# A change to a kernel

A Trainium2 kernel in Tile. Each change is traced through the code before it is run; then its result is given, and at the end why.

## The inputs

From the reference program:

~~~python
kernel_name = 'mk_gnn_resnorm_d4_gnn_r8_2e389d'
~~~

The reference program's inputs, by name, type and shape:

~~~text
x: float32 [12500, 32]
src: int32 [200000]
dst: int32 [200000]
edge_attr_10: float32 [200000, 10]
edge_attr_3: float32 [200000, 3]
edge_attr_5: float32 [200000, 5]
edge_weight: float32 [200000]
edge_weight1: float32 [200000, 1]
L0_gnn_W: float32 [6, 8, 8]
L1_gnn_lambda_max: float32 [1]
L1_gnn_cheb_W: float32 [96, 32]
L1_gnn_cheb_b: float32 [32]
L1_gnn_gat_W_src: float32 [32, 32]
L1_gnn_gat_b_src: float32 [32]
L1_gnn_gat_W_dst: float32 [32, 32]
L1_gnn_gat_b_dst: float32 [32]
L1_gnn_gat_attn: float32 [1, 32]
L2_gnn_W1: float32 [10, 16]
L2_gnn_W2: float32 [16, 896]
~~~

## The kernel

This version passes the check below. Parts that the changes do not touch are left out, as marked.

~~~python
import math
from contextlib import ExitStack, nullcontext
from types import SimpleNamespace
import concourse.bass as bass
import concourse.tile as tile
from concourse import mybir
from concourse.bass import ds
from concourse.masks import make_identity
from concourse._compat import with_exitstack
F32 = mybir.dt.float32
I32 = mybir.dt.int32
I16 = mybir.dt.int16
# ... lines 13 to 15 left out
AX = mybir.AxisListType
# ... lines 17 to 20 left out
P = 128
N, E, D, M = 12500, 200000, 32, 8
NB = -(-N // P)
NP = NB * P
TAIL = N - (NB - 1) * P
U, GT = 4, 4
C = U * GT
NTICK = -(-E // (C * P))
NT = NTICK * C
NG = NTICK * GT
EP = NT * P
W = 2
NBW = NB + W
ST, DC, CH, PITCH, BF = 68, 6144, 3072, 13, 46
# ... lines 35 to 43 left out
class Graph:
    def __init__(self, ctx, tc, a):
# ... lines 46 to 67 left out
        with tc.tile_pool(name="pre", bufs=1) as pre, \
                tc.tile_pool(name="preps", bufs=2, space=PSUM) as pps:
# ... lines 70 to 76 left out
            nc.vector.tensor_reduce(mn[:, 0, :], blk, AX.X, ALU.min)
            nc.vector.tensor_reduce(mn[:, 1, :], blk, AX.X, ALU.max)
            K = NG // 4
            mm = pre.tile([K, 8], F32, name="mm")
            for k in range(2):
                for c in range(4):
                    t = pps.tile([K, P], F32, name="t")
                    nc.tensor.transpose(t, mn[:, k, c * K:(c + 1) * K], self.ident)
                    nc.vector.tensor_reduce(mm[:, k * 4 + c:k * 4 + c + 1], t, AX.X,
# ... lines 86 to 88 left out
            for k, o in ((0, self.b0), (1, span)):
                bc = pps.tile([P, NG], F32, name="bc")
                for c in range(4):
                    nc.tensor.matmul(bc[:, c * K:(c + 1) * K],
                                     mm[:, k * 4 + c:k * 4 + c + 1].to_broadcast([K, P]),
# ... lines 94 to 96 left out
            nc.vector.tensor_reduce(widest, span, AX.X, ALU.max)
# ... lines 98 to 103 left out
    def over_edges(self, name, gathers, tiles, body, engines=(DVE,), before=None, dt=F32, unroll=2,
# ... lines 105 to 109 left out
        with tc.tile_pool(name=f"{name}_pipe", bufs=1) as pool, \
                tc.tile_pool(name=f"{name}_oh", bufs=ohbufs) as ohp, tc.For_i(0, self.rounds, 1):
# ... lines 112 to 118 left out
            def gather(pipe, s, idx):
# ... lines 120 to 125 left out
                got = [g]
                for k, (shape, source) in enumerate(tiles):
                    t = pipe.intermediate_tile(shape, source(0).dtype, name=f"in{k}")
                    nc.sync.dma_start(t, source(s))
                    got.append(t)
                return tuple(got)
            def compute(pipe, s, got):
                g, *rest = got if isinstance(got, tuple) else (got,)
# ... lines 134 to 139 left out
            tc.For_i_pipelined([load, gather, compute], 0, NTICK, 1, pool=pool, unroll=unroll,
                               staged_num_bufs=bufs)
    def begin(self, b, before=None):
        nc = self.nc
        nc.vector.tensor_copy(self.bi, b[0:1, :])
        nc.vector.scalar_tensor_tensor(
            self.rel, b[:, :, None].to_broadcast([P, NG, U]), -float(P), self.dstf,
# ... lines 147 to 149 left out
    def straight_on(self, name, table, tiles, steps, order, before=None, bufs=2):
        nc, tc, a = self.nc, self.tc, self.a
        with tc.tile_pool(name=f"{name}_ix", bufs=1) as one, \
                tc.tile_pool(name=f"{name}_rows", bufs=2) as rows:
# ... lines 154 to 157 left out
            for t in range(NTICK + len(steps)):
                for k in order:
                    if 0 <= t - 1 - k < NTICK:
                        state[t - 1 - k] = steps[k](t - 1 - k, *state[t - 1 - k])
                if t >= NTICK:
                    continue
                g = rows.tile([P, C, table.shape[1]], table.dtype, name="g", bufs=bufs)
# ... lines 165 to 168 left out
                got = [g]
                for k, (shape, source, n) in enumerate(tiles):
                    i = rows.tile(shape, source(0).dtype, name=f"in{k}", bufs=n)
                    nc.sync.dma_start(i, source(t))
                    got.append(i)
                state[t] = got
    def block(self, k, after=(), engines=(DVE,)):
# ... lines 176 to 185 left out
    def add_to_nodes(self, psum, acc, b, oh, feat, width):
        nc = self.nc
        ps = psum.tile([P, W, width], F32, name="ps")
        for h in range(W):
            for u in range(U):
                nc.tensor.matmul(ps[:, h, :], oh[:, u, h * P:(h + 1) * P], feat(u),
                                 start=(u == 0), stop=(u == U - 1))
        to = acc[:, ds(b, W), 0:width]
        return nc.vector.tensor_tensor(to, to, ps, op=ALU.add)
class Counts:
    def __init__(self, ctx, tc, a, gr, dram):
        self.nc, self.tc, self.a, self.gr = tc.nc, tc, a, gr
        self.matrix = dram.tile([NP, 1 << PITCH], BF16, name="matrix")
        self.keyrow = dram.tile([NTICK, C * P], F32, name="keyrow")
# ... lines 200 to 202 left out
    def order(self, row16):
        nc, tc, a = self.nc, self.tc, self.a
        with tc.tile_pool(name="row", bufs=1) as rp, \
                tc.tile_pool(name="rowps", bufs=1, space=PSUM) as rps:
            dst = rp.tile([NTICK, C, P], I32, name="dst")
            nc.scalar.dma_start(dst.rearrange("s c e -> s (c e)"), a["dst_row"])
            src = rp.tile([NTICK, C, P], I32, name="src")
            nc.scalar.dma_start(src.rearrange("s c e -> s (c e)"), a["src_row"])
            r16 = rp.tile([NTICK, C * P], I16, name="r16")
            nc.vector.tensor_copy(r16, dst.rearrange("s c e -> s (c e)"))
            nc.scalar.dma_start(row16[:, :], r16)
            mn = rp.tile([NTICK, C], F32, name="mn")
            mx = rp.tile([NTICK, C], F32, name="mx")
            nc.vector.tensor_reduce(mn, dst, AX.X, ALU.min)
            nc.vector.tensor_reduce(mx, dst, AX.X, ALU.max)
            key = rp.tile([NTICK, C * P], I32, name="key")
            nc.vector.tensor_single_scalar(key, dst.rearrange("s c e -> s (c e)"), KEY - 1,
                                           op=ALU.bitwise_and)
            keyf = rp.tile([NTICK, C * P], F32, name="keyf")
# ... lines 222 to 224 left out
            nx = rp.tile([NTICK, 2 * C], F32, name="nx")
            nc.vector.memset(nx, 1.0e9)
            nc.vector.tensor_copy(nx[:, 0:C], mn)
            nc.sync.dma_start(nx[0:NTICK - 1, C:], mn[1:NTICK, :])
            mxn = rp.tile([NTICK, C], F32, name="mxn")
            nc.vector.memset(mxn, 0.0)
            nc.vector.tensor_copy(mxn[:, 0:C - 1], mx[:, 1:C])
            nc.scalar.dma_start(mxn[0:NTICK - 1, C - 1:C], mx[1:NTICK, 0:1])
            tick = rp.tile([NTICK, 1], F32, name="tick")
            nc.gpsimd.iota(tick, pattern=[[0, 1]], base=0, channel_multiplier=1,
                           allow_small_or_imprecise_dtypes=True)
            of = rp.tile([NTICK, 5], F32, name="of")
# ... lines 237 to 242 left out
            bad = rp.tile([NTICK, 6, C], F32, name="bad")
# ... lines 244 to 258 left out
            sums = rp.tile([NTICK, 1], F32, name="sums")
            nc.vector.tensor_reduce(sums, bad.rearrange("s k c -> s (k c)"), AX.X, ALU.add)
            one = rp.tile([NTICK, 1], F32, name="one")
            nc.vector.memset(one, 1.0)
            ps = rps.tile([1, 1], F32, name="ps")
            nc.tensor.matmul(ps, sums, one, start=True, stop=True)
            nc.vector.tensor_tensor(self.flag, self.gr.rounds_tile, ps, op=ALU.add)
# ... lines 266 to 271 left out
    def build(self):
        nc, tc, a, gr = self.nc, self.tc, self.a, self.gr
        T0, T1 = SA * C, ST * C
        with tc.tile_pool(name="cnt", bufs=1) as one, tc.tile_pool(name="cntw", bufs=2) as work, \
                tc.tile_pool(name="cntps", bufs=1, space=PSUM) as psum:
            val = one.tile([P, T1], BF16, name="val")
            nc.vector.memset(val, 0.0)
            with tc.If(self.simple() > 0):
# ... lines 280 to 287 left out
                at = one.tile([P, T1], I32, name="at")
                nc.vector.tensor_single_scalar(at, src, PITCH, op=ALU.logical_shift_left)
                nc.vector.tensor_tensor(at, at, dst, op=ALU.bitwise_or)
# ... lines 291 to 296 left out
                nc.vector.tensor_tensor(spare, spare, lane[:, :, None].to_broadcast([P, 16, KT]),
# ... lines 298 to 308 left out
                def place(eq, others, tiles, sp):
                    k = eq.shape[1]
                    nc.vector.tensor_tensor(eq[:, :, 0], eq[:, :, 0],
                                            wgtb[:, None, :].to_broadcast([P, k, P]), op=ALU.mult)
                    n = work.tile([P, k], F32, name=f"n{others}")
                    nc.vector.tensor_reduce(n, eq[:, :, 0:1 + others].rearrange("p k o e -> p k (o e)"),
                                            AX.X, ALU.add)
                    if others:
                        seen = work.tile([P, k], F32, name="seen")
                        nc.vector.tensor_reduce(seen, eq[:, :, 2], AX.X, ALU.add)
# ... lines 319 to 324 left out
                    nc.vector.tensor_tensor(to, tiles(at), sp, op=ALU.bitwise_xor)
# ... lines 326 to 335 left out
                for b in range((T1 - T0) // KT):
# ... lines 337 to 339 left out
                    nc.sync.dma_start(row[:, lo:hi].rearrange("p k e -> p (k e)"),
                                      keys[:, (t - 1 + lo) * P:(t - 1 + hi) * P]
                                      .to_broadcast([P, (hi - lo) * P]))
# ... lines 343 to 347 left out
                    for o, k in ((1, 0), (2, 1), (0, 2)):
                        nc.vector.tensor_tensor(eq[:, :, k], row[:, o:o + KT], key[:, t:t + KT, None]
                                                .to_broadcast([P, KT, P]), op=ALU.is_equal)
# ... lines 351 to 362 left out
                    nc.scalar.dma_start(row, self.keyrow.rearrange("s (c e) -> s c e", e=P)
                                        [0:SA, c, :][None].to_broadcast([P, SA, P]))
                    eq = work.tile([P, SA, 1, P], BF16, name="eqe")
                    nc.vector.tensor_tensor(eq[:, :, 0], row, key[:, c:T0:C, None]
                                            .to_broadcast([P, SA, P]), op=ALU.is_equal)
# ... lines 368 to 381 left out
            nc.vector.tensor_reduce(most[:, 0:1], val[:, 0:T0], AX.X, ALU.max)
            nc.vector.tensor_reduce(most[:, 1:2], val[:, T0:T1], AX.X, ALU.max)
            nc.vector.scalar_tensor_tensor(most[:, 0:1], most[:, 0:1], float(C), most[:, 1:2],
                                           op0=ALU.mult, op1=ALU.max)
            ps = psum.tile([1, P], F32, name="ps")
            nc.tensor.transpose(ps, most[:, 0:1], gr.ident)
            m = one.tile([1, 1], F32, name="m")
            nc.vector.tensor_reduce(m, ps, AX.X, ALU.max)
# ... lines 390 to 393 left out
def split3(nc, pool, name, y, shape, y3=None):
# ... lines 395 to 398 left out
    nc.scalar.copy(y3[:, :, 0, :], y)
    nc.vector.tensor_tensor(r, y, y3[:, :, 0, :], op=ALU.subtract)
    nc.scalar.copy(y3[:, :, 1, :], r)
    nc.vector.tensor_tensor(y3[:, :, 2, :], r, y3[:, :, 1, :], op=ALU.subtract)
    return y3
def layernorm(tc, x, add):
    nc = tc.nc
    with tc.tile_pool(name="ln", bufs=1) as pool:
# ... lines 407 to 411 left out
        nc.vector.tensor_reduce(m, y, AX.X, ALU.add)
        nc.vector.tensor_scalar(m, m, -1.0 / D, None, op0=ALU.mult)
        nc.vector.tensor_tensor(y, y, m[:, :, None].to_broadcast([P, NB, D]), op=ALU.add)
        nc.scalar.activation(sq, y, AF.Square)
        nc.vector.tensor_reduce(v, sq, AX.X, ALU.add)
# ... lines 417 to 419 left out
        nc.vector.tensor_tensor(x, y, v[:, :, None].to_broadcast([P, NB, D]), op=ALU.mult)
# ... lines 421 to 423 left out
    to = table.rearrange("(b p) d -> p b d", p=P)
# ... lines 425 to 428 left out
def kernel_body(ctx: ExitStack, tc: tile.TileContext, a: dict, out: bass.AP):
# ... lines 430 to 436 left out
    row16 = dram.tile([NTICK, C * P], I16, name="row16")
# ... lines 438 to 442 left out
    half = NB // 2
    for lo, hi in ((0, half), (half, NB - 1)):
# ... lines 445 to 449 left out
    with tc.tile_pool(name="l0a", bufs=1) as outer:
        acc = outer.tile([P, NB, D + 1], F32, name="acc")
        with tc.tile_pool(name="l0", bufs=1) as one, tc.tile_pool(name="l0w", bufs=2) as work:
# ... lines 453 to 459 left out
            with tc.tile_pool(name="l0ps", bufs=4, space=PSUM) as psum:
# ... lines 461 to 463 left out
                def body(s, gx, sh, block, onehot):
                    counts.clear(s, zero)
                    ft = work.tile([P, C, F0], F32, name="ft")
                    f0 = gx[:, :, 0:M]
                    f1 = gx[:, :, M:].rearrange("p c (m j) -> p c j m", j=3)
                    s1 = work.tile([P, C, 5], F32, name="s1")
                    nc.scalar.copy(s1[:, :, 0:3], sh[:, :, 1:4])
                    nc.scalar.copy(s1[:, :, 3:5], sh[:, :, 1:3])
                    fx = work.tile([P, C, 5, M], F32, name="fx")
                    nc.scalar.copy(fx[:, :, 0:3, :], f1)
                    nc.scalar.copy(fx[:, :, 3:5, :], f1[:, :, 0:2, :])
                    nc.gpsimd.memset(ft[:, :, F0 - 1:F0], 1.0)
                    def prod(o, p0, p1):
                        nc.vector.tensor_tensor(o, p0, p1, op=ALU.mult)
                    def cols(t, lo, n):
                        return t[:, :, lo:lo + n][:, :, :, None].to_broadcast([P, C, n, M])
                    def view(lo):
                        return ft[:, :, lo:lo + 3 * M].rearrange("p c (k m) -> p c k m", m=M)
                    prod(ft[:, :, 0:D], gx, sh[:, :, 0:1].to_broadcast([P, C, D]))
                    prod(view(32), f0[:, :, None, :].to_broadcast([P, C, 3, M]), cols(s1, 0, 3))
                    t3 = work.tile([P, C, M, 3], F32, name="t3")
                    prod(t3.rearrange("p c m j -> p c j m"), fx[:, :, 0:3, :], cols(s1, 0, 3))
                    nc.vector.tensor_reduce(ft[:, :, 56:64], t3, AX.X, ALU.add)
                    ta = work.tile([P, C, 3, M], F32, name="ta")
                    tb = work.tile([P, C, 3, M], F32, name="tb")
# ... lines 489 to 492 left out
                    for lo, step, k in ((1, 2, 1), (2, 4, 0), (5, 2, 3)):
                        nc.scalar.copy(a9[:, :, lo:lo + step + 1:step],
                                       sh[:, :, 4 + k:5 + k].to_broadcast([P, C, 2]))
                    nc.scalar.mul(a9[:, :, 4:5], sh[:, :, 6:7], 2 * S3)
                    for at, op in ((0, ALU.subtract), (8, ALU.add)):
                        nc.vector.scalar_tensor_tensor(a9[:, :, at:at + 1], sh[:, :, 6:7], -S3,
                                                       sh[:, :, 8:9], op0=ALU.mult, op1=op)
                    tc_ = work.tile([P, C, 3, M], F32, name="tc")
                    for j in range(3):
                        o = (ta, tb, tc_)[j]
                        prod(o, fx[:, :, j:j + 1, :].to_broadcast([P, C, 3, M]), cols(a9, 3 * j, 3))
                    nc.vector.tensor_tensor(ta, ta, tb, op=ALU.add)
                    nc.vector.tensor_tensor(view(88), ta, tc_, op=ALU.add)
                    for q in range(GT):
                        b, oh = block(q), onehot(q)
                        ps = psum.tile([F0, W * P], F32, name="psT")
                        for u in range(U):
                            nc.tensor.matmul(ps, ft[:, q * U + u, :], oh[:, u, :], start=(u == 0),
                                             stop=(u == U - 1))
                        to = accT[:, ds(b * P, W * P)]
                        done.append(nc.vector.tensor_tensor(to, to, ps, op=ALU.add))
                def sh(s):
                    return a["sh"][ds(s, 1)].rearrange("o p c k -> p (o c) k")
                with tc.If(counts.simple() > 0) as way:
                    done.clear()
                    with tc.tile_pool(name="l0oh", bufs=3) as ohp:
# ... lines 519 to 525 left out
            with tc.tile_pool(name="l0ps2", bufs=2, space=PSUM) as psum:
                per = 14
                for b in range(0, NB, per):
                    ps = psum.tile([P, per, D + 1], F32, name="pn")
                    for k in range(per):
                        nc.tensor.matmul(ps[:, k, :], accT[:, (b + k) * P:(b + k + 1) * P], wbig,
                                         start=True, stop=True)
                    nc.scalar.copy(acc[:, b:b + per, :], ps)
# ... lines 534 to 541 left out
    def sums(name, table, y3, t):
        with tc.If(counts.good > 0) as way:
            with tc.tile_pool(name=f"{name}f", bufs=1) as one, \
                    tc.tile_pool(name=f"{name}g", bufs=4) as rows, \
                    tc.tile_pool(name=f"{name}m", bufs=4) as mats, \
                    tc.tile_pool(name=f"{name}o", bufs=3) as ohp, \
                    tc.tile_pool(name=f"{name}d", bufs=1, space=PSUM) as psd, \
                    tc.tile_pool(name=f"{name}p", bufs=2, space=PSUM) as psum:
                src = one.tile([P, (NTICK - ST) * C], I32, name="src")
                nc.sync.dma_start(src, a["src_col"][:, ST * C:])
                nc.vector.tensor_copy(gr.bi, gr.b0[0:1, :])
                nc.vector.scalar_tensor_tensor(
                    gr.rel, gr.b0[:, :, None].to_broadcast([P, NG, U]), -float(P), gr.dstf,
# ... lines 555 to 562 left out
                def dense(h, b):
# ... lines 564 to 573 left out
                    for j in range(nj):
                        nc.scalar.copy(accT[:, j * 512:(j + 1) * 512], banks[j])
                    per = 12
                    for k in range(0, CH // P, per):
                        pt = psum.tile([P, per, D], F32, name="pt", tag="ps")
# ... lines 579 to 581 left out
                        nc.scalar.copy(t[:, h * (CH // P) + k:h * (CH // P) + k + per, :], pt)
                done, ends = 0, []
                for s in range(ST, NTICK):
                    g = rows.tile([P, C, 3 * D], BF16, name="g")
                    for c in range(C):
                        at = (s - ST) * C + c
                        nc.gpsimd.indirect_dma_start(
                            out=g[:, c, :], out_offset=None, in_=table[:, :],
                            in_offset=bass.IndirectOffsetOnAxis(ap=src[:, at:at + 1], axis=0))
                    until = len(units) * (s - ST + 1) // (NTICK - ST)
# ... lines 592 to 611 left out
        with way.Else():
            with tc.tile_pool(name=f"{name}s", bufs=1) as one, \
                    tc.tile_pool(name=f"{name}ps", bufs=4, space=PSUM) as psum:
# ... lines 615 to 623 left out
    with tc.tile_pool(name="l1", bufs=1) as one, ExitStack() as after:
# ... lines 625 to 631 left out
        nc.sync.dma_start(bch, a["cheb_b"][None, :].to_broadcast([P, D]))
        bsd = one.tile([P, 2, D], F32, name="bsd")
        nc.sync.dma_start(bsd[:, 0, :], a["gat_b_src"][None, :].to_broadcast([P, D]))
        nc.sync.dma_start(bsd[:, 1, :], a["gat_b_dst"][None, :].to_broadcast([P, D]))
        attn = one.tile([P, D], F32, name="attn")
        nc.sync.dma_start(attn, a["gat_attn"].to_broadcast([P, D]))
        lam = one.tile([P, 1], F32, name="lam")
        nc.sync.dma_start(lam, a["lambda_max"][None, :].to_broadcast([P, 1]))
# ... lines 640 to 644 left out
        with tc.tile_pool(name="cheb", bufs=1) as cp:
            X = cp.tile([P, NB, 3 * D], F32, name="X")
            t = cp.tile([P, NB, D], F32, name="t")
            y3 = cp.tile([P, NB, 3, D], BF16, name="y3")
            dinv_b = dinv[:, :, None].to_broadcast([P, NB, D])
            for layer in range(2):
                nc.scalar.copy(X[:, :, 0:D], x if layer == 0 else h)
                for k in range(2):
                    xk = X[:, :, k * D:(k + 1) * D]
                    xn = X[:, :, (k + 1) * D:(k + 2) * D]
                    nc.vector.tensor_tensor(t, xk, dinv_b, op=ALU.mult)
                    table = tables3[2 * layer + k]
                    with tc.tile_pool(name=f"sp{layer}{k}", bufs=1) as sp:
                        store_table(nc, table, split3(nc, sp, "y", t, (NB, D), y3))
                    sums(f"c{layer}{k}", table, y3, t)
                    nc.vector.tensor_tensor(t, t, dinv_b, op=ALU.mult)
                    nc.scalar.activation(xn, xk, AF.Copy, scale=re[:, 2 * k + 1:2 * k + 2])
                    nc.vector.scalar_tensor_tensor(xn, t, re[:, 2 * k:2 * k + 1], xn, op0=ALU.mult,
                                                   op1=ALU.add)
                    if k == 1:
                        nc.vector.tensor_tensor(xn, xn, X[:, :, 0:D], op=ALU.subtract)
                with tc.tile_pool(name=f"mm{layer}", bufs=3) as work, \
                        tc.tile_pool(name=f"mmps{layer}", bufs=2, space=PSUM) as psum:
                    for b in range(0, NB, 4):
                        n = min(4, NB - b)
                        pt = psum.tile([3 * D, 4, P], F32, name="pt")
                        for k in range(n):
                            nc.tensor.transpose(pt[:, k, :], X[:, b + k, :], ident)
                        xt = work.tile([3 * D, 4, P], F32, name="xt")
                        nc.scalar.copy(xt[:, :n, :], pt[:, :n, :])
# ... lines 675 to 677 left out
                        nc.vector.tensor_tensor(h[:, b:b + n, :], po[:, :n, :],
                                                bch[:, None, :].to_broadcast([P, n, D]), op=ALU.add)
# ... lines 680 to 683 left out
        with tc.tile_pool(name="gmm", bufs=3) as work, \
                tc.tile_pool(name="gmmps", bufs=2, space=PSUM) as psum:
            fs = work.tile([P, NB, D], F32, name="fs", bufs=1)
            fd = work.tile([P, NB, D], F32, name="fd", bufs=1)
            for b in range(0, NB, 4):
# ... lines 689 to 693 left out
                nc.scalar.copy(xt[:, :n, :], pt[:, :n, :])
# ... lines 695 to 698 left out
                for k, o in ((0, fs), (1, fd)):
                    nc.vector.tensor_tensor(o[:, b:b + n, :], po[:, :n, k, :],
                                            bsd[:, k:k + 1, :].to_broadcast([P, n, D]), op=ALU.add)
# ... lines 702 to 710 left out
        with tc.tile_pool(name="selp", bufs=1) as sp:
# ... lines 712 to 714 left out
            nc.vector.tensor_copy(sel, m[:, :, None].to_broadcast([3 * C, C, P]))
# ... lines 716 to 719 left out
        def attend(name, over, deep):
            with tc.tile_pool(name=f"{name}w", bufs=2) as work, \
                    tc.tile_pool(name=f"{name}o", bufs=deep) as keep, \
                    tc.tile_pool(name=f"{name}pr", bufs=2, space=PSUM) as psr, \
                    tc.tile_pool(name=f"{name}pp", bufs=1, space=PSUM) as psp:
                last = []
                def prep(s, gx, row):
                    oht = keep.tile([P, GT, W, U * P], BF16, name="oht")
                    pf = work.tile([P, C, 3, D], F32, name="pf", bufs=1)
                    for q in range(GT):
# ... lines 730 to 734 left out
                        ps = psp.tile([P, U, 3 * D], F32, name="pf")
                        for u in range(U):
                            for w in range(W):
                                i = nc.tensor.matmul(
                                    ps[:, u, :], oht[:, q, w, u * P:(u + 1) * P],
# ... lines 740 to 742 left out
                        nc.scalar.copy(pf[:, q * U:(q + 1) * U],
                                       ps.rearrange("p u (k d) -> p u k d", k=3))
# ... lines 745 to 749 left out
                    nc.vector.tensor_tensor(z, z, attn[:, None, :].to_broadcast([P, C, D]), op=ALU.mult)
                    lg = keep.tile([P, 1, C], F32, name="lg")
                    nc.vector.tensor_reduce(lg[:, 0, :], z, AX.X, ALU.add)
# ... lines 753 to 756 left out
                    nc.scalar.copy(lt, pt)
                    return gx, oht, lg, lt
                def main(s, gx, oht, lg, lt):
                    mo = work.tile([P, GT * W, 1], F32, name="mo")
                    mw = work.tile([P, GT * W, 1], F32, name="mw")
                    for q in range(GT):
                        pr = psr.tile([P, U * P], F32, name="pr")
                        for u in range(U):
                            i = nc.tensor.matmul(pr[:, u * P:(u + 1) * P], sel[:, q * U + u, :], lt,
# ... lines 766 to 771 left out
                        for w in range(W):
                            k = q * W + w
                            junk = work.tile([P, U * P], BF16, name="junk")
                            nc.vector.tensor_tensor_reduce(junk, pen[:, w, :], pr, 1.0, mo[:, k, :],
# ... lines 776 to 779 left out
                def post(s, gx, oht, lg, mo, mw):
# ... lines 781 to 790 left out
                    nc.vector.tensor_reduce(lm, pm, AX.X, ALU.add)
                    nc.vector.tensor_tensor(lm, lg[:, 0, :], lm, op=ALU.subtract)
                    nc.vector.tensor_scalar(lm, lm, 0.0, None, op0=ALU.min)
                    ft = work.tile([P, C, D + 1], F32, name="ft", bufs=1)
                    nc.scalar.activation(ft[:, :, D], lm, AF.Exp)
                    i = nc.vector.tensor_tensor(ft[:, :, 0:D], gx,
                                                ft[:, :, D:D + 1].to_broadcast([P, C, D]), op=ALU.mult)
                    f3 = split3(nc, work, "ft", ft, (C, D + 1))
                    for q in range(GT):
# ... lines 800 to 805 left out
                        nc.scalar.copy(oh, po)
                        b = gr.block(s * GT + q, [i])
                        ps = psp.tile([P, W, 3 * (D + 1)], F32, name="ps", bufs=2)
                        for w in range(W):
                            for u in range(U):
                                nc.tensor.matmul(ps[:, w, :], oh[:, u, w * P:(w + 1) * P],
                                                 f3[:, q * U + u].rearrange("p k d -> p (k d)"),
                                                 start=(u == 0), stop=(u == U - 1))
                        for w in range(W):
                            to = acc3[:, ds(b + w, 1), :].rearrange("p o f -> p (o f)")
                            nc.vector.scalar_tensor_tensor(to, to, mo[:, q * W + w, :], ps[:, w, :],
                                                           op0=ALU.mult, op1=ALU.add)
                over(prep, main, post)
        def rows_of(t):
            return row16[ds(t, 1), :].to_broadcast([P, C * P])
# ... lines 821 to 834 left out
        nc.vector.tensor_tensor(h, acc3[:, 0:NB, 0:D], den[:, :, None].to_broadcast([P, NB, D]),
# ... lines 836 to 839 left out
    with tc.tile_pool(name="l2a", bufs=1) as outer:
        acc3 = outer.tile([P, NBW, 3 * D], F32, name="acc3")
        nc.vector.memset(acc3, 0.0)
        with tc.tile_pool(name="l2", bufs=1) as one:
            ch = math.sqrt(2.0) / math.sqrt(10.0) / math.sqrt(16.0)
            vd = PW_V * INV_SQRT3 * ch
            ve = PW_V * math.sqrt(1.5) * ch
            R = P // U
            w1 = one.tile([U * 10, U, R], F32, name="w1")
            nc.vector.memset(w1, 0.0)
            wz = one.tile([P, 24, 16], F32, name="wz")
            wv = one.tile([P, 8, 16], F32, name="wv")
            with tc.tile_pool(name="w2p", bufs=1) as wp:
                scl = wp.tile([P, 3], F32, name="scl")
                nc.sync.dma_start(scl, a["w2_scale"])
                rv = wp.tile([P, 2, 8, 16], F32, name="rv")
                nc.vector.memset(rv, 0.0)
                for u in range(U):
                    nc.sync.dma_start(w1[u * 10:(u + 1) * 10, u, 0:16], a["W1"])
                    for e in range(2):
                        for k, r in enumerate(((0, 2, 4), (1, 3, 6))[e]):
                            nc.sync.dma_start(wz[u * R + e * 16:u * R + (e + 1) * 16,
                                                 k * 8:(k + 1) * 8, :], a["W2i"][:, r])
                        nc.scalar.dma_start(rv[u * R:u * R + 16, e], a["W2"][:, 5 + e])
                for k in range(3):
                    wk = wz[:, k * 8:(k + 1) * 8, :]
                    nc.vector.tensor_scalar(wk, wk, scl[:, k:k + 1], None, op0=ALU.mult)
                nc.vector.tensor_scalar(wv, rv[:, 0], vd, None, op0=ALU.mult)
                nc.vector.scalar_tensor_tensor(wv, rv[:, 1], -ve / 3.0, wv, op0=ALU.mult, op1=ALU.add)
            wzf = wz.rearrange("p o c -> p (o c)")
            wvf = wv.rearrange("p o i -> p (o i)")
            w1f = w1.rearrange("p u c -> p (u c)")
            xd3 = one.tile([P, NBW, 3, D], BF16, name="xd3")
            nc.vector.memset(xd3[:, NB:, :, :], 0.0)
            with tc.tile_pool(name="nv", bufs=1) as np_:
                split3(nc, np_, "xd", x, (NB, D), xd3[:, 0:NB])
                nv = np_.tile([P, NT, 3], F32, name="nv")
                nc.sync.dma_start(nv, a["vec_col"])
                nn = np_.tile([P, NT, 4], F32, name="nn")
                r = np_.tile([P, NT], F32, name="r")
                nc.scalar.dma_start(r, a["norm_col"])
                nc.vector.tensor_scalar(nn[:, :, 3], r, TANH_GAIN, None, op0=ALU.mult)
                sq = np_.tile([P, NT, 3], F32, name="sq")
                nc.scalar.activation(sq, nv, AF.Square)
                nc.vector.tensor_reduce(r, sq, AX.X, ALU.add)
                nc.scalar.activation(r, r, AF.Sqrt)
                nc.vector.reciprocal(r, r)
                nc.vector.tensor_tensor(nn[:, :, 0:3], nv, r[:, :, None].to_broadcast([P, NT, 3]),
                                        op=ALU.mult)
                nc.sync.dma_start(normal[:, :], nn.rearrange("p t j -> p (t j)"))
            ncol = one.tile([P, NG, W], F32, name="ncol")
            ncolf = ncol.rearrange("p g w -> p (g w)")
            def before(bcur):
                for w in range(W):
                    nc.vector.tensor_scalar(ncol[:, :, w], bcur, float(P), gr.pw[:, w:w + 1],
                                            op0=ALU.mult, op1=ALU.add)
            class Gated:
                def __init__(self, ctx, name):
                    self.work = ctx.enter_context(tc.tile_pool(name=f"{name}w", bufs=2))
                    self.work1 = ctx.enter_context(tc.tile_pool(name=f"{name}v", bufs=1))
                    self.ohp = ctx.enter_context(tc.tile_pool(name=f"{name}oh", bufs=3 * GT))
                    self.psw = ctx.enter_context(tc.tile_pool(name=f"{name}pw", bufs=2, space=PSUM))
                    self.psp = ctx.enter_context(tc.tile_pool(name=f"{name}pp", bufs=1, space=PSUM))
# ... lines 903 to 912 stand in the diff
                    for w in range(W):
                        nc.vector.tensor_scalar(
                            t.oht[q][:, w, :], t.row[:, q * U * P:(q + 1) * U * P],
                            ncolf[:, ds((t.s * GT + q) * W + w, 1)], None, op0=ALU.is_equal)
                def own(self, t, q):
                    b = gr.block(t.s * GT + q, (), (PE,))
                    ps = self.psp.tile([P, U, 3 * D], F32, name="pd")
                    for u in range(U):
                        for w in range(W):
# ... lines 922 to 931 stand in the diff
                            nc.tensor.transpose(po[:, u, w * P:(w + 1) * P],
# ... lines 933 to 944 stand in the diff
                    elif part == 1:
                        nc.scalar.copy(t.xk[:, :, :, e, :], xv.rearrange("p c m j -> p c j m"))
                    else:
                        nc.vector.tensor_tensor(t.pr[:, :, e], xv, t.n[:, :, None, 0:3]
                                                .to_broadcast([P, C, M, 3]), op=ALU.mult)
                def along(self, t):
                    nc.vector.tensor_reduce(t.z[:, :, 16:32], t.pr.rearrange("p c e m j -> p c (e m) j"),
                                            AX.X, ALU.add)
                def turn(self, t):
                    t.zT = self.work.tile([P, GT, P], F32, name="zT")
                    pt = self.psp.tile([P, GT, P], F32, name="pt")
                    for q in range(GT):
                        nc.tensor.transpose(pt[:, q, :],
                                            t.z[:, q * U:(q + 1) * U, :].rearrange("p u i -> p (u i)"),
                                            ident)
                    nc.scalar.copy(t.zT, pt)
                def hidden_rows(self, t):
                    t.hT = self.work.tile([P, GT, P], F32, name="hT")
                    pt = self.psp.tile([P, GT, P], F32, name="pt")
                    nc.tensor.matmul(pt.rearrange("p q e -> p (q e)"), w1f,
                                     t.emb.rearrange("p q e -> p (q e)"), start=True, stop=True)
                    nc.scalar.activation(t.hT, pt, AF.Relu)
                def hidden(self, t):
                    t.h = self.work.tile([P, GT, U, R], F32, name="h")
                    pt = self.psp.tile([P, GT, P], F32, name="pt")
                    for q in range(GT):
                        nc.tensor.matmul(pt[:, q, :], t.emb[:, q, :], w1f, start=True, stop=True)
                    nc.scalar.activation(t.h.rearrange("p q u c -> p q (u c)"), pt, AF.Relu)
                def weights(self, t, i):
                    q, v = i // 2, i % 2 * 2
                    if i == 0:
                        t.r = self.work.tile([P, C, 48], F32, name="r")
                    t.pw[i] = pw = self.psw.tile([P, 2, 512], F32, name="pw")
                    for k in range(2):
                        rows = slice((v + k) * R, (v + k + 1) * R)
                        nc.tensor.matmul(pw[:, k, 0:384], t.zT[rows, q, :], wzf[rows, :],
                                         start=True, stop=True)
                    for k in range(2):
                        rows = slice((v + k) * R, (v + k + 1) * R)
                        nc.tensor.matmul(pw[:, k, 384:512], t.hT[rows, q, :], wvf[rows, :],
                                         start=True, stop=True)
                def times_h(self, t, i):
                    q, v = i // 2, i % 2 * 2
                    t.p[i] = self.work.tile([P, 2, 48, 16], F32, name="p")
                    nc.vector.tensor_tensor(
                        t.p[i][:, :, 0:24, :], t.pw[i][:, :, 0:384].rearrange("p k (o c) -> p k o c", c=16),
# ... lines 991 to 1012 stand in the diff
                    nc.vector.tensor_tensor(fv, fv, t.r[:, :, 24:48].rearrange("p c (k o) -> p c o k", k=3),
# ... lines 1014 to 1020 stand in the diff
                        nc.scalar.copy(t.f3[:, :, 0, :], t.ft)
                    elif k == 1:
                        t.fr = self.work1.tile([P, C, D], F32, name="fr")
                        nc.vector.tensor_tensor(t.fr, t.ft, t.f3[:, :, 0, :], op=ALU.subtract)
                    elif k == 2:
                        nc.scalar.copy(t.f3[:, :, 1, :], t.fr)
                    else:
                        nc.vector.tensor_tensor(t.f3[:, :, 2, :], t.fr, t.f3[:, :, 1, :], op=ALU.subtract)
                def sums(self, t, half):
                    t.ps = self.psp.tile([P, 2, W, 3 * D], F32, name="ps")
                    for k in range(2):
                        q = 2 * half + k
                        for w in range(W):
                            for u in range(U):
                                nc.tensor.matmul(t.ps[:, k, w, :], t.oh[q][:, u, w * P:(w + 1) * P],
                                                 t.f3[:, q * U + u].rearrange("p k d -> p (k d)"),
                                                 start=(u == 0), stop=(u == U - 1))
                def add(self, t, q):
                    to = acc3[:, ds(gr.block(t.s * GT + q), W), :]
                    nc.vector.tensor_tensor(to, to, t.ps[:, q % 2], op=ALU.add)
            PAIRS = C // 2
            def loads(t):
                return (row16[ds(t, 1), :].to_broadcast([P, C * P]),
                        a["emb"][ds(t, 1)].rearrange("o k q e -> k (o q) e"),
                        normal[:, ds(t * (C * 4), C * 4)].rearrange("p (c j) -> p c j", j=4))
            shapes = ([P, C * P], [U * 10, GT, P], [P, C, 4])
            def looped(do):
                def body(s, g, rest, block, onehot):
                    t = do.start(s, g[:, :, 0, :], *rest)
# ... lines 1050 to 1057 stand in the diff
                    do.along(t)
                    do.turn(t)
                    do.hidden_rows(t)
                    do.hidden(t)
# ... lines 1062 to 1068 stand in the diff
                    for k in range(4):
                        do.part(t, k)
                    for half in range(2):
                        do.sums(t, half)
                        for k in range(2):
                            do.add(t, 2 * half + k)
                gr.over_edges("l2g", [tables[1]],
                              [(shapes[k], lambda t, k=k: loads(t)[k]) for k in range(3)],
                              body, before=before, dt=BF16, unroll=2)
            def straight(do):
                with tc.tile_pool(name="l2ix", bufs=1) as ixp, tc.tile_pool(name="l2in", bufs=2) as inp:
                    src = ixp.tile([P, NT], I32, name="src")
                    nc.sync.dma_start(src, a["src_col"])
                    gr.begin(gr.b0, before)
                    ticks, got = {}, {}
                    def call(s, what, *args):
# ... lines 1085 to 1099 stand in the diff
                            if new < NTICK:
                                g = inp.tile([P, C, D], F32, name="g")
                                got[new] = [g]
                                for k in range(3):
                                    o = inp.tile(shapes[k], loads(0)[k].dtype, name=f"in{k}",
# ... lines 1105 to 1128 stand in the diff
                straight(Gated(arm, "l2s"))
            with way.Else(), ExitStack() as arm:
                looped(Gated(arm, "l2l"))
        for k in (1, 2):
            nc.vector.tensor_tensor(acc3[:, :, 0:D], acc3[:, :, 0:D],
                                    acc3[:, :, k * D:(k + 1) * D], op=ALU.add)
        layernorm(tc, x, acc3[:, 0:NB, 0:D])
    with tc.tile_pool(name="l3s", bufs=1) as one:
        t = one.tile([P, NB, D], F32, name="t")
        y3 = one.tile([P, NB, 3, D], BF16, name="y3")
        with tc.tile_pool(name="sp3", bufs=1) as sp:
            store_table(nc, tables3[4], split3(nc, sp, "y", x, (NB, D), y3))
        sums("l3", tables3[4], y3, t)
        layernorm(tc, x, t)
    nc.sync.dma_start(out[0:(NB - 1) * P, :].rearrange("(b p) d -> p b d", p=P), x[:, :NB - 1, :])
    nc.sync.dma_start(out[(NB - 1) * P:N, :], x[:TAIL, NB - 1, :])
def _layout(i):
    import numpy as np
    def edges(v, pad):
        v = np.asarray(v)
        return np.concatenate([v, np.full((EP - E, *v.shape[1:]), pad, v.dtype)])
    def columns(v):
        return np.ascontiguousarray(v.reshape(NT, P, *v.shape[1:]).swapaxes(0, 1))
    def ticks(v):
        return np.ascontiguousarray(v.reshape(NTICK, C, P, *v.shape[1:]).swapaxes(1, 2))
    src, dst = edges(i["src"], 0), edges(i["dst"], NP - 1)
    vec = edges(i["edge_attr_3"], 1)
    w = np.asarray(i["L0_gnn_W"])
    w0 = np.zeros((F0, D + 1), w.dtype)
    scale = np.ones((F0, 1), w.dtype)
    w0[0:8, 0:8] = w[0]
    w0[56:64, 0:8] = w[3]
    for k in range(3):
        w0[8 + k:32:3, 8 + k:32:3] = w[1]
        for lo, c in ((32, 2), (64, 4), (88, 5)):
            w0[lo + 8 * k:lo + 8 * k + 8, 8 + k:32:3] = w[c]
    w0[F0 - 1, D] = 1
    scale[8:64] = S3
    scale[64:88] = S6
    scale[88:112] = S10
    w2 = np.asarray(i["L2_gnn_W2"]).reshape(16, 7, 16, 8)
    ch = math.sqrt(2.0) / math.sqrt(10.0) / math.sqrt(16.0)
    w2_scale = np.zeros((U, 2, 16, 3), w.dtype)
    w2_scale[:, 0, :, 0:2] = PW_S * ch
    w2_scale[:, 1, :, 0:2] = PW_S * INV_SQRT3 * math.sqrt(3.0) * ch
    w2_scale[:, 0, :, 2] = PW_V * INV_SQRT3 * math.sqrt(3.0) * ch
    w2_scale[:, 1, :, 2] = PW_V * math.sqrt(1.5) * ch
    w2_scale = w2_scale.reshape(P, 3)
    return {
        "x": np.ascontiguousarray(i["x"]),
        "ends": np.ascontiguousarray(np.stack([ticks(src), ticks(dst)], 1).swapaxes(1, 2)),
        "dst_col": columns(dst),
        "src_col": columns(src),
        "dst_row": dst.reshape(NTICK, C * P),
        "src_row": src.reshape(NTICK, C * P),
        "sh": ticks(np.concatenate([edges(i["edge_weight1"], 0), vec, edges(i["edge_attr_5"], 0)], 1)),
        "vec_col": columns(vec),
        "norm_col": columns(edges(i["edge_weight"], 0)),
        "emb": np.ascontiguousarray(edges(i["edge_attr_10"], 0).reshape(NTICK, GT, U, P, 10)
                                    .transpose(0, 2, 4, 1, 3).reshape(NTICK, U * 10, GT, P)),
        "w0": w0,
# ... lines 1190 to 1216 left out
~~~

## The check

Each version is built for the chip and then run in the instruction-level simulator with its race detector on. The run must end, and the outputs must be finite and agree with the reference within bounds. A version can fail by a data race, a semaphore race, a deadlock, NaN or inf, wrong values, a read of memory that it has not written, or a refusal by the build. The simulator fills memory that was never written with NaN and refuses most reads of bytes that still belong to an earlier tile. Tile gives a tile its slot at its first write; tiles of one tag take their slots in the order in which the code first writes them, while other ready work may be reordered; a deadlock over slots is found when the kernel is built.

## Change 1, to the kernel above

~~~diff
--- before.py
+++ after.py
@@ -903,10 +903,6 @@
                 def start(self, s, g, row, emb, n):
                     t = SimpleNamespace(s=s, g=g, row=row, emb=emb, n=n, oht=[None] * GT, oh=[None] * GT,
                                         pw=[None] * PAIRS, p=[None] * PAIRS, vs=[None] * PAIRS)
-                    t.xe = self.work1.tile([P, C, D], F32, name="xe")
-                    t.z = self.work1.tile([P, C, 32], F32, name="z")
-                    t.xk = self.work.tile([P, C, 3, 2, M], F32, name="xk")
-                    t.pr = self.work1.tile([P, C, 2, M, 3], F32, name="pr")
                     return t
                 def nodes(self, t, q):
                     t.oht[q] = self.work.tile([P, W, U * P], BF16, name="oht", bufs=3)
@@ -922,10 +918,7 @@
                             nc.tensor.matmul(ps[:, u, :], t.oht[q][:, w, u * P:(u + 1) * P],
                                              xd3[:, ds(b + w, 1)].rearrange("p o k d -> p (o k d)"),
                                              start=(w == 0), stop=(w == W - 1))
-                    if q % 2 == 0:
-                        t.xd = self.work1.tile([P, 2 * U, 3, D], F32, name="xd")
-                    at = (q % 2) * U
-                    nc.scalar.copy(t.xd[:, at:at + U], ps.rearrange("p u (k d) -> p u k d", k=3))
+                    t.pd = ps
                     po = self.psp.tile([P, U, W * P], BF16, name="po")
                     for u in range(U):
                         for w in range(W):
@@ -933,12 +926,17 @@
                                                 t.oht[q][:, w, u * P:(u + 1) * P], gr.identb)
                     t.oh[q] = self.ohp.tile([P, U, W * P], BF16, name="oh")
                     nc.scalar.copy(t.oh[q], po)
-                def rows(self, t, half):
-                    o = t.xe[:, half * 2 * U:(half + 1) * 2 * U, :]
-                    nc.vector.tensor_tensor(o, t.xd[:, :, 0, :], t.xd[:, :, 1, :], op=ALU.add)
-                    nc.vector.tensor_tensor(o, o, t.xd[:, :, 2, :], op=ALU.add)
+                def rows(self, t, q):
+                    if q == 0:
+                        t.xe = self.work1.tile([P, C, D], F32, name="xe")
+                    nc.vector.tensor_reduce(t.xe[:, q * U:(q + 1) * U, :],
+                                            t.pd.rearrange("p u (k d) -> p u d k", k=3), AX.X, ALU.add)
                 def split(self, t, e, part):
                     of = (t.g, t.xe)[e]
+                    if (e, part) == (0, 0):
+                        t.z = self.work1.tile([P, C, 32], F32, name="z")
+                        t.xk = self.work.tile([P, C, 3, 2, M], F32, name="xk")
+                        t.pr = self.work1.tile([P, C, 2, M, 3], F32, name="pr")
                     xv = of[:, :, M:].rearrange("p c (m j) -> p c m j", j=3)
                     if part == 0:
                         nc.scalar.copy(t.z[:, :, e * M:(e + 1) * M], of[:, :, 0:M])
@@ -991,22 +989,22 @@
                         t.h[:, q, v:v + 2, None, 0:16].to_broadcast([P, 2, 24, 16]), op=ALU.mult)
                     t.vs[i] = self.work.tile([P, 2, 128], F32, name="vs")
                     nc.scalar.copy(t.vs[i], t.pw[i][:, :, 384:512])
-                def times_x(self, t, i):
-                    for k in range(2):
-                        nc.gpsimd.tensor_tensor(
-                            t.p[i][:, k, 24:48, :].rearrange("p (k o) i -> p k o i", k=3),
-                            t.vs[i][:, k].rearrange("p (o i) -> p o i", i=16)[:, None]
-                            .to_broadcast([P, 3, 8, 16]),
-                            t.xk[:, 2 * i + k].rearrange("p k e m -> p k (e m)")[:, :, None, :]
-                            .to_broadcast([P, 3, 8, 16]), op=ALU.mult)
+                def times_x(self, t, i, k):
+                    nc.gpsimd.tensor_tensor(
+                        t.p[i][:, k, 24:48, :].rearrange("p (k o) i -> p k o i", k=3),
+                        t.vs[i][:, k].rearrange("p (o i) -> p o i", i=16)[:, None].to_broadcast([P, 3, 8, 16]),
+                        t.xk[:, 2 * i + k].rearrange("p k e m -> p k (e m)")[:, :, None, :]
+                        .to_broadcast([P, 3, 8, 16]), op=ALU.mult)
                 def add_up(self, t, i):
                     nc.vector.tensor_reduce(t.r[:, 2 * i:2 * i + 2, :], t.p[i], AX.X, ALU.add)
                 def tanh(self, t):
                     t.th = self.work1.tile([P, C, 16], F32, name="th")
                     nc.scalar.activation(t.th, t.r[:, :, 0:16], AF.Tanh)
+                def features(self, t):
                     t.ft = self.work1.tile([P, C, D], F32, name="ft")
+                    nc.vector.tensor_tensor(t.th, t.th, t.n[:, :, 3:4].to_broadcast([P, C, 2 * M]),
+                                            op=ALU.mult)
                     nc.scalar.copy(t.ft[:, :, 0:M], t.th[:, :, 0:M])
-                def features(self, t):
                     fv = t.ft[:, :, M:].rearrange("p c (o k) -> p c o k", k=3)
                     nc.vector.tensor_tensor(fv, t.r[:, :, 16:24, None].to_broadcast([P, C, M, 3]),
                                             t.n[:, :, None, 0:3].to_broadcast([P, C, M, 3]), op=ALU.mult)
@@ -1014,7 +1012,6 @@
                                             op=ALU.add)
                     nc.vector.tensor_tensor(fv, fv, t.th[:, :, M:, None].to_broadcast([P, C, M, 3]),
                                             op=ALU.mult)
-                    nc.vector.tensor_tensor(t.ft, t.ft, t.n[:, :, 3:4].to_broadcast([P, C, D]), op=ALU.mult)
                 def part(self, t, k):
                     if k == 0:
                         t.f3 = self.work1.tile([P, C, 3, D], BF16, name="f3")
@@ -1050,8 +1047,7 @@
                     for q in range(GT):
                         do.nodes(t, q)
                         do.own(t, q)
-                        if q % 2:
-                            do.rows(t, q // 2)
+                        do.rows(t, q)
                     for e in range(2):
                         for k in range(3):
                             do.split(t, e, k)
@@ -1062,7 +1058,8 @@
                     for i in range(PAIRS):
                         do.weights(t, i)
                         do.times_h(t, i)
-                        do.times_x(t, i)
+                        for k in range(2):
+                            do.times_x(t, i, k)
                         do.add_up(t, i)
                     do.tanh(t)
                     do.features(t)
@@ -1085,15 +1082,18 @@
                         if 0 <= s < NTICK:
                             getattr(do, what)(ticks[s], *args)
                     beside = (
-                        ((1, "nodes", 0), (1, "hidden_rows"), (-1, "tanh"), (-2, "add", 2), (-2, "add", 3)),
-                        ((-1, "features"), (1, "own", 0), (1, "nodes", 1)),
-                        ((-1, "part", 0), (1, "own", 1), (1, "nodes", 2), (1, "split", 0, 2)),
-                        ((1, "split", 0, 0), (-1, "part", 1), (1, "rows", 0), (1, "own", 2), (1, "nodes", 3)),
-                        ((-1, "part", 2), (1, "split", 0, 1), (1, "own", 3)),
-                        ((-1, "part", 3), (1, "hidden"), (1, "rows", 1)),
-                        ((1, "split", 1, 2), (1, "along"), (1, "split", 1, 0), (1, "split", 1, 1),
-                         (-1, "sums", 0)),
-                        ((1, "turn"), (-1, "add", 0), (-1, "add", 1), (-1, "sums", 1)))
+                        ((), ((-1, "tanh"), (1, "own", 0), (1, "nodes", 1), (1, "rows", 0), (-2, "add", 2),
+                                           (-2, "add", 3), (1, "hidden_rows"))),
+                        (((-1, "features"),), ((1, "own", 1), (1, "nodes", 2), (1, "rows", 1))),
+                        (((1, "split", 0, 0), (-1, "part", 0), (1, "split", 0, 2)),
+                         ((1, "own", 2), (1, "nodes", 3), (1, "rows", 2))),
+                        (((-1, "part", 1), (-1, "part", 2)),
+                         ((1, "own", 3), (1, "split", 0, 1), (1, "rows", 3))),
+                        (((-1, "part", 3), (1, "split", 1, 2)),
+                         ((1, "split", 1, 0), (1, "split", 1, 1), (1, "hidden"), (1, "along"))),
+                        ((), ((-1, "sums", 0),)),
+                        ((), ((1, "turn"), (-1, "add", 0), (-1, "add", 1))),
+                        ((), ((-1, "sums", 1), (2, "nodes", 0))))
                     with tc.manual_schedule():
                         for s in range(-2, NTICK + 2):
                             new = s + 2
@@ -1105,24 +1105,26 @@
                                                  bufs=(2, 2, 4)[k])
                                     nc.sync.dma_start(o, loads(new)[k])
                                     got[new].append(o)
-                            if 0 <= s + 1 < NTICK:
-                                ticks[s + 1] = do.start(s + 1, *got.pop(s + 1))
+                                ticks[new] = do.start(new, *got.pop(new))
                             for i in range(PAIRS):
                                 if i + 1 < PAIRS:
                                     call(s, "weights", i + 1)
                                 call(s, "times_h", i)
-                                if new < NTICK:
-                                    for c in (2 * i, 2 * i + 1):
+                                for k in range(2):
+                                    if new < NTICK:
+                                        c = 2 * i + k
                                         at = new * C + c
                                         nc.gpsimd.indirect_dma_start(
                                             out=g[:, c, :], out_offset=None, in_=tables[1][:, :],
                                             in_offset=bass.IndirectOffsetOnAxis(ap=src[:, at:at + 1], axis=0))
-                                call(s, "times_x", i)
+                                    call(s, "times_x", i, k)
+                                for d, what, *args in beside[i][0]:
+                                    call(s + d, what, *args)
                                 if i:
                                     call(s, "add_up", i - 1)
                                 else:
                                     call(s - 1, "add_up", PAIRS - 1)
-                                for d, what, *args in beside[i]:
+                                for d, what, *args in beside[i][1]:
                                     call(s + d, what, *args)
                             call(s + 1, "weights", 0)
             with tc.If(counts.good > 0) as way, ExitStack() as arm:
~~~

### Trace

1. Hunks in order.
- `start` no longer makes `xe`, `z`, `xk`, `pr`.
- `own` drops the SBUF copy `xd` and keeps `t.pd = ps`, PSUM tag "pd", one buffer.
- `rows(t, q)` now reduces PSUM straight into `xe[:, q*U:(q+1)*U, :]`, and makes `xe` at q = 0.
- `split` makes `z`, `xk`, `pr` at (0, 0).
- `times_x` takes k and issues one GpSimd product.
- `tanh` loses `ft`. `features` makes it, scales `th` by `n[..., 3]`, then copies; the final scaling of `ft` goes.
- `looped` calls `rows(t, q)` and `times_x(t, i, k)`.
- `beside` becomes pairs of lists, one before and one after `add_up`; `nodes 0` moves to distance 2.
- `ticks[new]` is made two rounds ahead, and gathers alternate with `times_x` halves.

2. Operands of the new reduce. "pd" is `[P, U, 3 * D]` F32: 4*96*4 = 1536 bytes, one bank. The view "p u (k d) -> p u d k" has shape [P, 4, 32, 3] with steps 96, 1, 32; the output slice is [P, 4, 32] F32. VectorE is the engine, and the Trainium skill's PSUM page lets VectorE read PSUM at any dtype aligned to its element. There is one tensor input, so the limit of one PSUM input per VectorE instruction holds. The sum of the three parts equals the two removed adds apart from fp32 rounding.

3. Can a later `own` overwrite "pd" before `rows` reads it? By hand in round s, tick s+1: trip 0 has own 0, nodes 1, rows 0; trip 1 own 1, nodes 2, rows 1; trip 2 own 2, nodes 3, rows 2; trip 3 own 3, split 0 1, rows 3. Every `rows` q precedes own q+1 in the code, so `t.pd` names the right tile and its one slot has a reader to wait for. Tile orders the PE write behind the VectorE read. In `looped`, `do.own(t, q)` is followed at once by `do.rows(t, q)`.

4. Does `nodes 0` at distance 2 find its tick? In round s = -2, new = 0: `ticks[new] = do.start(new, *got.pop(new))` sits within `if new < NTICK`, before the trips, so `ticks[0]` exists at trip 7 for `(2, "nodes", 0)`. Its row was loaded just above. Own 0 of tick 0 comes in round -1, trip 0. At s = NTICK-2, `call` rejects tick NTICK. The missing `start` for s+1 was done a round earlier.

5. The oht slots, three. Trip 7 writes tick s+2's block 0; own 3 finished with tick s+1's last one at trip 3. In trips 0 to 2 at most two are held before own frees one. The slots never run out.

6. Input slots. Row has two: row(s+2) replaces row(s), last read by nodes 3 in trip 2 of round s-1. Emb has two: emb(s) was last read by hidden in trip 4 of round s-1. `n` has four: n(s+2) replaces n(s-2), last read by features in trip 1 of round s-1. Within round s, n(s-1) still serves features, and three others stand beside it: exactly four. `g` has two: g(s) was last read by split 0 1 in trip 3 of round s-1, and g(s+2) is first written by the gather in round s, trip 0.

7. The tiles that moved. `xe`: first written by rows 0 in trip 0; tick s's copy was last read by split 1 1 in trip 4 of the previous round. Rows 3 (trip 3) completes it before split 1 2 (trip 4). `z` and `pr` are created by split 0 0, which now comes before split 0 2 in trip 2's list; the old list had 0 2 first, and the reorder matches the new creation point. In `looped`, e = 0, k = 0 is first too. Previous `z` is read by turn in trip 6, previous `pr` by along in trip 4. `along` follows both split x 2 calls, and `turn` follows split 1 0 and along, so z's 32 columns are all written.

8. `xk`, two slots: xk(s+1) is first written in trip 3 of round s while xk(s) serves `times_x`. It takes xk(s-1), last read in trip 7 of round s-1. Its two e halves come from split 0 1 and split 1 1, both before round s+1 reads them.

9. Tail of a tick. Round s trip 0: `add_up(PAIRS - 1)` of s-1, then tanh from the second list, so `r` is full. Trip 1: features of s-1 precedes add_up 0 of tick s; `r` has two slots anyway. Part 0 in trip 2 reads `ft`; parts 1 and 2 run in trip 3, part 3 in trip 4, sums 0 in trip 5. The single `f3` is rewritten in trip 2 after sums 1 of the previous round's trip 7. `th` is rewritten after features is done.

10. Values of features: scalars give th*n3; vectors give fv*th[M:]*n3. Formerly the same factors were applied at the end. `2 * M` = 16 matches th. `ft[:, :, M:]` is written by `fv`, columns 0 to 7 by the copy: nothing unwritten.

11. PSUM "ps", one slot: sums 1 of s-2 (round s-1, trip 7), add 2 and 3 of s-2 (round s, trip 0), sums 0 of s-1 (trip 5), add 0 and 1 (trip 6), sums 1 (trip 7). Alternation holds, and `t.ps` is not replaced before its adds. "pt": hidden_rows trip 0, hidden trip 4, turn trip 6, each emptied by its own ScalarE instruction. `hT(s+1)` takes the slot of hT(s-1), last read by weights 7 in trip 6 of round s-1.

12. The oh slots, twelve. Own 0 of s+1 in trip 0 takes the slot of tick s-2, whose last blocks were read by sums 1 in trip 7 of round s-1. Ticks s-1, s and s+1 then fill exactly twelve; released in time.

13. `times_x` halves: both k come before `add_up(i)`, which sits in trip i+1, or the next round for i = 7. The two-slot `p` and `vs` keep their order. A gather between the halves writes g(s+2), which no product reads. GpSimd touches only SBUF here, as its lack of PSUM access demands.

14. Space: `xd` (8*96*4 = 3072 bytes) goes, no tile grows, and banks stay 4 + 4 = 8. The lines of `gr.block` that choose registers are left out; only the place of the calls shifts.

15. The riskiest new access is the VectorE read of single-slot "pd" directly from PSUM, closed by each `rows` q standing before own q+1. The exactly full oh and `n` pools also close. No fault was found; the forecast is a pass.

Verdict before the run: it passes the check (chance of passing: 88 in 100).

### Result

The version passed the check. It also gave the right result on a Trainium2 chip.

## Why change 1 passed

A near version read memory that it had not written, or went out of bounds:

~~~text
RuntimeError: Attempt to read data for sbuf tensor r_96623 (id: 6956) accessed memory that's potentially conflicting with
  - nv_96300 (line 876, id: 6926)
~~~

From that version to this one:

~~~diff
--- before.py
+++ after.py
@@ -1083,5 +1083,5 @@
                             getattr(do, what)(ticks[s], *args)
                     beside = (
-                        (((-1, "tanh"),), ((1, "own", 0), (1, "nodes", 1), (1, "rows", 0), (-2, "add", 2),
+                        ((), ((-1, "tanh"), (1, "own", 0), (1, "nodes", 1), (1, "rows", 0), (-2, "add", 2),
                                            (-2, "add", 3), (1, "hidden_rows"))),
                         (((-1, "features"),), ((1, "own", 1), (1, "nodes", 2), (1, "rows", 1))),
~~~

The easiest place to break is `tanh` of tick s-1. `add_up(i)` fills `t.r[:, 2 * i:2 * i + 2, :]` and runs one trip late, so pair 7 of tick s-1 is summed only in trip 0 of round s, by `call(s - 1, "add_up", PAIRS - 1)`. `tanh` reads `t.r[:, :, 0:16]` over all 16 columns of C. In this version `(-1, "tanh")` stands in `beside[0][1]`, which is run after that call, so columns 14 and 15 are written first.

The near version differs only in having `(-1, "tanh")` in the first list, run before the `if i: ... else:` that makes the call. For tick 0, in round 1, pairs 0 to 6 are summed and columns 14 and 15 are not. The message names a read of `r_96623` over bytes of `nv_96300`, a tile of the pool "nv" already closed. The reader is not named, but `tanh` is the only call moved, and the only other reader of `r`, `features`, stands in trip 1, after the delayed `add_up`.

The rule comes from the check and the message: most reads of bytes that still belong to an earlier tile are refused, this one among them. Code order decides, since no write of those columns precedes the read for Tile to order it behind. In the kernel before the change, `beside[0]` ran wholly after `add_up`.

The trace in hindsight. Step 9 decided it: "add_up(PAIRS - 1) of s-1, then tanh from the second list, so `r` is full" names the exact order that the near version breaks. Step 15 picked the PSUM read of "pd" as the riskiest access; the near version shows that the order of `add_up` and `tanh` was also fragile. Step 14 noted that the register lines of `gr.block` are left out; the pass settles that doubt for this version, and the correct result on the chip does so there.

To carry over. When a software-pipelined schedule is split into calls before and after a delayed step, check that each consumer of the whole tile, here `tanh` over `r`, comes after the last delayed write, here the previous tick's final `add_up`.
